# A change to a kernel

A Trainium2 kernel in raw Bass. Each change is traced through the code before it is run; then its result is given, and at the end why.

## The inputs

The reference program's inputs, by name, type and shape:

~~~text
x: float32 [3125, 256]
src: int32 [50000]
dst: int32 [50000]
edge_type_8: int32 [50000]
L0_gnn_W1: float32 [8, 256, 256]
L0_gnn_Wroot1: float32 [256, 256]
L0_gnn_b1: float32 [256]
L0_gnn_W2: float32 [8, 256, 256]
L0_gnn_Wroot2: float32 [256, 256]
L0_gnn_b2: float32 [256]
L1_gnn_W: float32 [256, 64]
L1_gnn_Wl: float32 [4, 64]
L1_gnn_Wr: float32 [4, 64]
L1_gnn_b: float32 [64]
~~~

## The kernel

This version passes the check below. Parts that the changes do not touch are left out, as marked.

~~~python
from contextlib import ExitStack
import numpy as np
import concourse.bass as bass
from concourse import mybir
F32 = mybir.dt.float32
F16 = mybir.dt.float16
I32 = mybir.dt.int32
U8 = mybir.dt.uint8
ALU = mybir.AluOpType
ACT = mybir.ActivationFunctionType
PE = mybir.EngineType.PE
DVE = mybir.EngineType.DVE
P = 128
SHIFT = 7
def build_gnn(nc, x, src, dst, etype, W1, Wroot1, b1, W2, Wroot2, b2, Wg, Wl, Wr, bg, out):
    N, D = x.shape
    E = src.shape[0]
    R = W1.shape[0]
    OD, HEADS = Wg.shape[1], Wl.shape[0]
    TILES = -(-N // P)
    TAIL = N - (TILES - 1) * P
    KH = D // P
    EP = next(p for p in range(P, 0, -1) if E % p == 0)
    EC = E // EP
    CHUNKS = -(-(E // P + TILES) // 16) * 16
    GROUPS = CHUNKS // 4
    TURNS = GROUPS // 4
    PLAIN_TURNS = 2
# ... lines 29 to 31 left out
    YC = R * D // 512
    BESIDE = {PLAIN_TURNS: ("hist", 2, 0), PLAIN_TURNS + 1: ("hist", 3, 2 * 5 * YC),
              PLAIN_TURNS + 2: ("perm", 3, 0)}
    PERM_BESIDE = 3 * 5 * YC
    assert PLAIN_TURNS + 3 == TILES // 5 and 5 * 5 * YC == EC // 4 and PERM_BESIDE % 4 == 0
    HC = TILES * R
    TW = OD + HEADS
    AW = D + HEADS
    EPS_LN, EPS_ROW, SLOPE = 1e-5, 1e-12, 0.2
    y_dram = nc.dram_tensor("y_rows", (TILES * P * R, D), F32, kind="Internal").ap()
    tab_dram = nc.dram_tensor("attention_rows", (TILES * P, TW), F32, kind="Internal").ap()
    y_tiles = y_dram.rearrange("(t p r) d -> p t (r d)", p=P, r=R)
    tab_tiles = tab_dram.rearrange("(t p) c -> p t c", p=P)
    with ExitStack() as ctx:
        def sb(name, shape, dt):
            return ctx.enter_context(nc.sbuf_tensor(name, shape, dt))
        def sem(name):
            return ctx.enter_context(nc.semaphore(name))
        bank = [ctx.enter_context(nc.psum_tensor(f"bank{i}", [P, 512], F32)) for i in range(6)]
        turn16 = [ctx.enter_context(nc.psum_tensor(f"turn16_{i}", [P, 1024], F16)) for i in range(2)]
        root_ps, turn_ps, count_ps, hist_ps = bank[2:6]
        perm_ps = [t[:, :].bitcast(F32) for t in turn16]
        iota16 = sb("iota16", [P, 512], F16)
        iota4 = sb("iota4", [P, P, 4], F16)
        lane_no = sb("lane_no", [P, 1], F32)
        ident = sb("ident", [P, P], F32)
        ident16 = sb("ident16", [P, P], F16)
        before = sb("before", [P, P], F32)
        ones = sb("ones", [P, P], F32)
        zeros16 = sb("zeros16", [P, CHUNKS], F16)
        eps_col = sb("eps_col", [P, 1], F32)
        bias1 = sb("bias1", [P, D], F32)
        bias2 = sb("bias2", [P, D], F32)
        biasg = sb("biasg", [P, OD], F32)
        xb = sb("xb", [P, TILES * D], F32)
        acc = sb("acc", [P, TILES * AW], F32)
        feed = sb("feed", [P, 5, D], F32)
        hT = sb("hT", [P, 5, D], F32)
        w_sb = sb("w_sb", [P, KH, R * D], F32)
        wroot_sb = sb("wroot_sb", [P, KH, D], F32)
        stats = sb("stats", [P, TILES, 6], F32)
        mv = sb("mv", [P, TILES, 2], F32)
        rstd = sb("rstd", [P, TILES], F32)
        rcnt = sb("rcnt", [P, HC], F32)
        wg_sb = sb("wg_sb", [P, KH, OD], F32)
        head_w = sb("head_w", [OD, OD + 2 * HEADS], F32)
        x1T = sb("x1T", [OD, 5, P], F32)
        tabst = sb("tabst", [P, TILES, TW], F32)
        el_tab = sb("el_tab", [P, TILES * HEADS], F32)
# ... lines 81 to 85 left out
        tile_f, pos, tile_rel = (lists[:, k, :] for k in range(3, 6))
        run = lists[:, 6:8, :]
# ... lines 88 to 91 left out
        cend = sb("cend", [P, TILES], F32)
        start = sb("start", [P, TILES], F32)
        tid_f = sb("tid_f", [1, CHUNKS], F32)
# ... lines 95 to 129 left out
        zbuf = sb("zbuf", [P, 4, 4, HEADS], F32)
        trash = sb("trash", [P, 4, R], F32)
        expo = rows[:, :, :].rearrange("p s d -> p (s d)")
        x_in, e_in, b_in = sem("x_in"), sem("e_in"), sem("b_in")
        w1_in, w2_in, wg_in = sem("w1_in"), sem("w2_in"), sem("wg_in")
        pool_const, const_done = sem("pool_const"), sem("const_done")
        dve_link = sem("dve_link")
        stats_done, sqrt_done = sem("stats_done"), sem("sqrt_done")
        normed = sem("normed")
        fed, turned, hT_done = sem("fed"), sem("turned"), sem("hT_done")
# ... lines 140 to 150 left out
        idx_placed, pool_passed = sem("idx_placed"), sem("pool_passed")
# ... lines 152 to 156 left out
        x1_prod, x1_out, tab_prod, tab_out = sem("x1_prod"), sem("x1_out"), sem("tab_prod"), sem("tab_out")
# ... lines 158 to 163 left out
        def at_least(eng, s, value):
            if not (isinstance(value, int) and value <= 0):
                eng.wait_ge(s, value)
        def turns(eng, step, lag, count=GROUPS, ring=4, peel=0):
            first = peel or (2 if lag >= 2 else 1)
            for i in range(first):
                for q in range(ring):
                    step(i, q)
            with eng.Fori(first, count // ring) as i:
                for q in range(ring):
                    step(i, q)
            for q in range(lag):
                step(count // ring, q)
        def item(i, q, lag, count=GROUPS, ring=4):
            i2, q2 = i + (q - lag) // ring, (q - lag) % ring
            there = not isinstance(i, int) or 0 <= ring * i2 + q2 < count
            return there, ring * i2 + q2, i2, q2
        def tile_ids(engine, o, g):
# ... lines 182 to 184 left out
            return ids
        def node_tile(t, width=D):
            return bass.ds(t * width, width)
        def block_numbers(q, n, blocks, first):
            at = first + (q * YC + n) * blocks
            return range(at, at + blocks)
        block = ctx.enter_context(nc.Block())
        @block.sync
        def _(sp):
            sp.dma_start(dst_i[:, :], dst.rearrange("(p c) -> p c", p=EP)).then_inc(e_in, 16)
            sp.dma_start(src_i[:, :], src.rearrange("(p c) -> p c", p=EP)).then_inc(e_in, 16)
            sp.dma_start(et_i[:, :], etype.rearrange("(p c) -> p c", p=EP)).then_inc(e_in, 16)
            sp.wait_ge(const_done, 1)
            sp.dma_start(xb[:, 0:(TILES - 1) * D].rearrange("p (t d) -> p t d", d=D),
                         x[0:(TILES - 1) * P, :].rearrange("(t p) d -> p t d", p=P)).then_inc(x_in, 16)
            sp.dma_start(xb[0:TAIL, (TILES - 1) * D:], x[(TILES - 1) * P:, :]).then_inc(x_in, 16)
            def load_weights(W, Wroot, done):
                for k in range(KH):
                    sp.dma_start(w_sb[:, k, :].rearrange("p (r e) -> p r e", r=R),
                                 W[:, k * P:(k + 1) * P, :].rearrange("r p e -> p r e")).then_inc(done, 16)
                sp.dma_start(wroot_sb[:, :, :], Wroot.rearrange("(k p) e -> p k e", p=P)).then_inc(done, 16)
            load_weights(W1, Wroot1, w1_in)
            sp.dma_start(bias1[:, :], b1.unsqueeze(0).broadcast_to([P, D])).then_inc(b_in, 16)
            sp.dma_start(bias2[:, :], b2.unsqueeze(0).broadcast_to([P, D])).then_inc(b_in, 16)
            sp.dma_start(biasg[:, :], bg.unsqueeze(0).broadcast_to([P, OD])).then_inc(b_in, 16)
            sp.dma_start(wg_sb[:, :, :], Wg.rearrange("(k p) e -> p k e", p=P)).then_inc(wg_in, 16)
            with nc.allow_non_contiguous_dma(reason="two 64 x 4 matrices, turned"):
                sp.dma_start(head_w[:, OD:OD + HEADS], Wr.rearrange("h o -> o h")).then_inc(wg_in, 16)
                sp.dma_start(head_w[:, OD + HEADS:], Wl.rearrange("h o -> o h")).then_inc(wg_in, 16)
            def store_y(layer):
                with sp.Fori(0, TILES) as t:
                    for n in range(YC):
                        sp.wait_ge(y_out, (t + layer * TILES) * YC + n + 1)
                        sp.dma_start(y_tiles[:, bass.ds(t, 1), n * 512:(n + 1) * 512],
                                     ystage[:, n:n + 1, :]).then_inc(y_stored[n], 16)
            store_y(0)
            sp.wait_ge(root_prod, TILES)
            load_weights(W2, Wroot2, w2_in)
            sp.wait_ge(added1, CHUNKS)
            store_y(1)
            for n in range(5):
                sp.wait_ge(tab_out, (n + 1) * TILES // 5)
                part = slice(n * TILES // 5, (n + 1) * TILES // 5)
                sp.dma_start(tab_tiles[:, part, :], tabst[:, part, :]).then_inc(tab_stored, 16)
            for t in range(0, TILES, 5):
                sp.wait_ge(out_done, t // 5 + 1)
                last = t + 5 >= TILES
                full = TILES - 1 - t if last else 5
                sp.dma_start(out[t * P:(t + full) * P, :].rearrange("(t p) d -> p t d", p=P),
                             xb[:, t * D:(t + full) * D].rearrange("p (t d) -> p t d", d=D)).then_inc(out_stored, 16)
                if last:
                    sp.dma_start(out[(TILES - 1) * P:, :], xb[0:TAIL, (TILES - 1) * D:]).then_inc(out_stored, 16)
            sp.wait_ge(out_stored, 16 * (-(-TILES // 5) + 1))
        @block.gpsimd
        def _(pool):
            pool.iota(iota16[:, :], [[1, 512]], base=0, channel_multiplier=0,
                      allow_small_or_imprecise_dtypes=True).then_inc(pool_const, 1)
            pool.iota(iota4[:, :, :], [[1, P], [0, 4]], base=0, channel_multiplier=0,
                      allow_small_or_imprecise_dtypes=True).then_inc(pool_const, 1)
            pool.iota(lane_no[:, :], [[1, 1]], base=0, channel_multiplier=1,
                      allow_small_or_imprecise_dtypes=True).then_inc(pool_const, 1)
            def feed_tiles(phase):
                def step(i, q):
                    t = 5 * i + q
                    if phase != 1:
                        pool.wait_ge(normed, t + 1 + phase // 2 * TILES)
                    at_least(pool, turned, t - 4 + phase * TILES)
                    pool.tensor_copy(feed[:, q, :], acc[:, node_tile(t)]).then_inc(fed, 1)
                turns(pool, step, 0, TILES, 5)
            def gather(layer, o, table, ring, used):
                def place(q, g):
                    pool.tensor_copy(idx_ring[:, 4 * q:4 * q + 4], o.idx[:, bass.ds(4 * g, 4)]).then_inc(idx_placed, 1)
                def step(i, q):
                    g = 8 * i + q
                    at_least(pool, used, g - 3)
                    pool.wait_ge(idx_placed, g + 1 + layer * (GROUPS + 1))
                    pool.sem_inc(pool_passed, 1)
                    for u in range(4):
                        if u == 2:
                            place((q + 1) % 8, g + 1)
                        s = 4 * (q % 4) + u
                        pool.indirect_dma_start(
                            out=ring[:, s, :], out_offset=None, in_=table,
                            in_offset=bass.IndirectOffsetOnAxis(ap=idx_ring[:, 4 * q + u:4 * q + u + 1], axis=0),
                        ).then_inc(landed[s], 16)
                place(0, 0)
                turns(pool, step, 0, GROUPS, 8)
            feed_tiles(0)
            pool.wait_ge(order_done, 1)
            for n in range(YC):
                pool.wait_ge(y_stored[n], 16 * TILES)
            gather(0, by_dst, y_dram, rows, summed1)
            pool.wait_ge(added1, CHUNKS)
            feed_tiles(1)
            for n in range(YC):
                pool.wait_ge(y_stored[n], 32 * TILES)
            gather(1, by_dst, y_dram, rows, summed2)
            feed_tiles(2)
            pool.wait_ge(order_done, 2)
            pool.wait_ge(tab_stored, 80)
            gather(2, by_src, tab_dram, arows, rhs_done)
            for n in range(5):
                pool.wait_ge(plus_done, n + 1)
                xs = xb[:, 5 * n * D:5 * (n + 1) * D]
                pool.tensor_tensor(xs, xs, expo[:, (n % 2) * 5 * D:(n % 2 + 1) * 5 * D], ALU.add).then_inc(out_done, 1)
        @block.tensor
        def _(pe):
            def turn_tile(i, q, phase):
                there, t, _, tq = item(i, q, 0, TILES, 5)
                if there:
                    pe.wait_ge(fed, t + 1 + phase * TILES)
                    at_least(pe, hT_done, t + phase * TILES)
                    for k in range(KH):
                        last = pe.transpose(turn_ps[:, k * P:(k + 1) * P], feed[:, tq, k * P:(k + 1) * P], ident[:, :])
                    last.then_inc(turned, 1)
            def product_tile(i, q, layer, beside=None):
                there, t, _, tq = item(i, q, 1, TILES, 5)
                if there:
                    pe.wait_ge(hT_done, t + 1 + layer * TILES)
                    for n in range(YC):
                        at_least(pe, y_out, (t + layer * TILES) * YC + n - 1)
                        for k in range(KH):
                            last = pe.matmul(bank[n % 2][:, :], hT[:, tq, k * P:(k + 1) * P],
                                             w_sb[:, k, n * 512:(n + 1) * 512], start=(k == 0), stop=(k == KH - 1))
                        last.then_inc(y_prod, 1)
                        if beside:
                            beside(n)
                    at_least(pe, root_out, t + layer * TILES)
                    for k in range(KH):
                        last = pe.matmul(root_ps[:, 0:D], hT[:, tq, k * P:(k + 1) * P], wroot_sb[:, k, :],
                                         start=(k == 0), stop=(k == KH - 1))
                    last.then_inc(root_prod, 1)
# ... lines 317 to 331 left out
            def open_sum(ps, width):
                pe.matmul(ps[:, 0:width], zeros16[:, 0:P], zeros16[:, 0:width], start=True, stop=False,
                          skip_group_check=True)
            def sum_counts(n):
                pe.wait_ge(counts_ready, n + 1)
                at_least(pe, counts_read, n)
                pe.matmul(count_ps[:, 0:TILES], ones[0:EP, :], n_in[:, :], start=True, stop=True)
                pe.matmul(count_ps[:, TILES:2 * TILES], before[0:EP, :], n_in[:, :],
                          start=True, stop=True).then_inc(counts_summed, 1)
            pe.wait_ge(const_done, 1)
            sum_counts(0)
            pe.wait_ge(w1_in, 16 * (KH + 1))
            def layer1(i, q):
                turn_tile(i, q, 0)
                product_tile(i, q, 0)
            for q in range(5):
                layer1(0, q)
            with pe.Fori(1, PLAIN_TURNS) as i:
                for q in range(5):
                    layer1(i, q)
            for i, (kind, blocks, first) in BESIDE.items():
                if first == 0:
                    if kind == "hist":
                        open_sum(hist_ps, HC)
                    else:
                        open_sum(perm_ps[0], CHUNKS)
                        open_sum(perm_ps[1], CHUNKS)
                def beside(q, n):
                    for c4 in block_numbers(q, n, blocks, first):
                        (histogram if kind == "hist" else permute)(c4, c4 % 4)
# ... lines 362 to 405 left out
            def layer2(i, q):
                turn_tile(i, q, 1)
                product_tile(i, q, 1)
# ... lines 409 to 417 left out
            def step2(i, q):
                there, g, gi, gq = item(i, q, 1)
                if there:
                    sum_rows(g, gi, gq, 1, hot2, added2, summed2)
                    permute(g + GROUPS, gq)
            turns(pe, step2, 1)
            pe.wait_ge(wg_in, 48)
            def table_rows(i, q):
                turn_tile(i, q, 2)
                there, t, _, tq = item(i, q, 1, TILES, 5)
                if there:
                    pe.wait_ge(hT_done, t + 1 + 2 * TILES)
                    at_least(pe, x1_out, t)
                    for k in range(KH):
                        last = pe.matmul(bank[0][0:OD, 0:P], wg_sb[:, k, :], hT[:, tq, k * P:(k + 1) * P],
                                         start=(k == 0), stop=(k == KH - 1))
                    last.then_inc(x1_prod, 1)
                there, t, _, tq = item(i, q, 2, TILES, 5)
                if there:
                    pe.wait_ge(x1_out, t + 1)
                    at_least(pe, tab_out, t)
                    pe.matmul(bank[1][:, 0:TW + HEADS], x1T[:, tq, :], head_w[:, :],
                              start=True, stop=True).then_inc(tab_prod, 1)
            turns(pe, table_rows, 2, TILES, 5)
            pe.wait_ge(tab_out, TILES)
            pe.wait_ge(order_done, 2)
            def step3(i, q):
                there, g, gi, gq = item(i, q, 4)
                if there:
                    pe.wait_ge(rhs_done, g + 1)
                    pe.wait_ge(hot3_w, g + 1)
                    for u in range(4):
                        s = 4 * gq + u
                        at_least(pe, added3, 4 * (g - 1) + u + 1)
                        last = pe.matmul(bank[u][:, 0:AW], hot[:, s, :], arhs[:, s, :], start=True, stop=True)
                        last.then_inc(summed3, 1)
                there, g, _, gq = item(i, q, 1)
                if there:
                    look_up(g, gq, tile_ids(PE, by_src, g), el_tab, HEADS, hotT3, z_done, looked3)
                there, g, _, gq = item(i, q, 0)
                if there:
                    turn_hot(g, gq, hot3, hotT3, turnT3)
            turns(pe, step3, 4)
        @block.scalar
        def _(act):
            def square_roots(n):
                act.wait_ge(stats_done, n + 1)
                act.activation(rstd[:, :], mv[:, :, 1], ACT.Sqrt, bias=eps_col[:, 0:1]).then_inc(sqrt_done, 1)
            def turned_out(i, q, phase):
                there, t, _, tq = item(i, q, 0, TILES, 5)
                if there:
                    act.wait_ge(turned, t + 1 + phase * TILES)
                    if phase < 2:
                        at_least(act, root_prod, t - 4 + phase * TILES)
                    else:
                        at_least(act, x1_prod, t - 4)
                    act.activation(hT[:, tq, :], turn_ps[:, 0:D], ACT.Relu).then_inc(hT_done, 1)
            def pieces_out(i, q, layer, beside=None):
                there, t, _, tq = item(i, q, 1, TILES, 5)
                if there:
                    for n in range(YC):
                        act.wait_ge(y_prod, (t + layer * TILES) * YC + n + 1)
                        at_least(act, y_stored[n], 16 * (t + layer * TILES))
                        act.activation(ystage[:, n, :], bank[n % 2][:, :], ACT.Copy).then_inc(y_out, 1)
                        if beside:
                            beside(n)
                    act.wait_ge(root_prod, t + 1 + layer * TILES)
                    act.activation(acc[:, node_tile(t)], root_ps[:, 0:D], ACT.Copy).then_inc(root_out, 1)
            def high_lanes(g, b, o, before_):
                act.wait_ge(perm_lane, g + before_ + 1)
                for u in range(4):
                    last = act.activation(lanes_hi[:, b, :, u], lanes[:, b, :, u], ACT.Copy,
                                          scale=o.hi[:, bass.ds(4 * g + u, 1)])
                last.then_inc(perm_hi, 1)
            act.wait_ge(const_done, 1)
            square_roots(0)
            def layer1(i, q):
                turned_out(i, q, 0)
                pieces_out(i, q, 0)
            for q in range(5):
                layer1(0, q)
            with act.Fori(1, PLAIN_TURNS + 2) as i:
                for q in range(5):
                    layer1(i, q)
            _, blocks, first = BESIDE[PLAIN_TURNS + 2]
            def beside(q, n):
                for c4 in block_numbers(q, n, blocks, first):
                    high_lanes(c4, c4 % 4, by_dst, 0)
# ... lines 506 to 512 left out
            def hot_turned(g, gq, turned_, used):
                act.wait_ge(turned_, g + 1)
                at_least(act, used, g - 1)
                return act.activation(hotT[:, gq % 2, :], turn16[gq % 2][:, 0:512], ACT.Copy)
# ... lines 517 to 529 left out
            def layer2(i, q):
                turned_out(i, q, 1)
                pieces_out(i, q, 1)
            turns(act, layer2, 1, TILES, 5)
            turns(act, lambda i, q: high_lanes(4 * i + q, q, by_src, GROUPS), 0)
            square_roots(1)
            def table_rows(i, q):
                turned_out(i, q, 2)
                there, t, _, tq = item(i, q, 1, TILES, 5)
                if there:
                    act.wait_ge(x1_prod, t + 1)
                    at_least(act, tab_prod, t - 4)
                    act.activation(x1T[:, tq, :], bank[0][0:OD, 0:P], ACT.Copy).then_inc(x1_out, 1)
            turns(act, table_rows, 1, TILES, 5, 2)
            def step3(i, q):
                there, g, _, gq = item(i, q, 2)
                if there:
                    act.wait_ge(z_done, g + 1)
                    at_least(act, summed3, 4 * (g - 3))
                    act.activation(arhs[:, 4 * gq:4 * gq + 4, D:AW], zbuf[:, gq, :, :], ACT.Exp).then_inc(e_done, 1)
                    act.activation(hot[:, 4 * gq:4 * gq + 4, :], hot16[:, 4 * gq:4 * gq + 4, :],
                                   ACT.Copy).then_inc(hot3_w, 1)
                there, g, _, gq = item(i, q, 0)
                if there:
                    hot_turned(g, gq, turnT3, looked3).then_inc(hotT3, 1)
            turns(act, step3, 2)
            for n in range(5):
# ... lines 557 to 563 left out
                act.wait_ge(below, 2 * n + 2)
                act.activation(e5, e5, ACT.Copy, bias=-1.0).then_inc(exp_done, 1)
        @block.vector
        def _(dve):
            linked = [0]
            def link(ins):
                linked[0] += 1
                ins.then_inc(dve_link, 1)
                dve.wait_ge(dve_link, linked[0])
            def norm_tiles(n):
                with dve.Fori(0, TILES) as t:
                    dve.bn_stats(stats[:, bass.ds(t, 1), :].rearrange("p a b -> p (a b)"), xb[:, node_tile(t)])
                link(dve.drain())
                for t in range(TILES):
                    dve.bn_aggr(mv[:, t, :], stats[:, t, :])
                link(dve.drain())
                dve.nop().then_inc(stats_done, 1)
                dve.wait_ge(sqrt_done, n + 1)
                link(dve.reciprocal(rstd[:, :], rstd[:, :]))
                with dve.Fori(0, TILES) as t:
                    dve.tensor_scalar(acc[:, node_tile(t)], xb[:, node_tile(t)],
                                      mv[:, bass.ds(t, 1), 0:1].rearrange("p a b -> p (a b)"),
                                      rstd[:, bass.ds(t, 1)], ALU.subtract, ALU.mult).then_inc(normed, 1)
            real = slice(0, EC)
            def conv_row():
                link(dve.scalar_tensor_tensor(out=tmp_i[:, real], in0=src_i[:, :], scalar=float(R), in1=et_i[:, :],
                                              op0=ALU.mult, op1=ALU.add))
                return tmp_i[:, real]
            def count(n, o, key, payload):
                link(dve.tensor_scalar(tmp_i[:, real], key, SHIFT, None, ALU.arith_shift_right))
                link(dve.tensor_copy(tile_f[:, real], tmp_i[:, real]))
                at_least(dve, counts_summed, n)
                for k in range(TILES):
                    dve.tensor_scalar(o.member[:, k, :], tile_f[:, :], float(k), None, ALU.is_equal, ALU.add,
                                      accum_out=n_in[:, k:k + 1])
                link(dve.drain())
                dve.nop().then_inc(counts_ready, 1)
                link(dve.tensor_scalar(low_i[:, real], key, P - 1, None, ALU.bitwise_and))
                if n == 0:
                    link(dve.tensor_copy(low16[:, real], low_i[:, real]))
                    link(dve.scalar_tensor_tensor(out=tile_rel[:, real], in0=tile_f[:, real], scalar=float(R),
                                                  in1=et_i[:, :], op0=ALU.mult, op1=ALU.add))
                row = payload()
                link(dve.tensor_scalar(tmp2_i[:, real], row, 4, None, ALU.arith_shift_right))
                link(dve.tensor_copy(o.hi[:, real], tmp2_i[:, real]))
                link(dve.tensor_scalar(tmp2_i[:, real], row, 15, None, ALU.bitwise_and))
                link(dve.scalar_tensor_tensor(out=pos[:, real], in0=tmp2_i[:, real], scalar=float(P),
                                              in1=low_i[:, real], op0=ALU.mult, op1=ALU.add))
                link(dve.tensor_scalar(o.lo[:, real], pos[:, real], 1.0, None, ALU.add))
            def place(n, o):
                dve.wait_ge(counts_summed, n + 1)
                link(dve.tensor_scalar(tot_i[:, :], count_ps[:, 0:TILES], float(P - 1), None, ALU.add))
                link(dve.tensor_scalar(tot_i[:, :], tot_i[:, :], SHIFT, None, ALU.arith_shift_right))
                link(dve.tensor_copy(nch[:, :], tot_i[:, :]))
                link(dve.tensor_tensor_scan(cend[:, :], nch[:, :], zeros16[:, 0:TILES], 0.0, ALU.add, ALU.add))
                link(dve.tensor_tensor(start[:, :], cend[:, :], nch[:, :], ALU.subtract))
                link(dve.scalar_tensor_tensor(out=start[:, :], in0=start[:, :], scalar=float(P),
                                              in1=count_ps[:, TILES:2 * TILES], op0=ALU.mult, op1=ALU.add))
                dve.nop().then_inc(counts_read, 1)
                link(dve.tensor_scalar(start[:, :], start[:, :], -1.0, None, ALU.add))
                link(dve.memset(pos[:, :], -1.0))
                link(dve.memset(tid_f[:, :], 0.0))
                for k in range(TILES):
                    link(dve.tensor_tensor_scan(run[:, k % 2, :], o.member[:, k, :], zeros16[0:EP, :],
                                                start[0:EP, k:k + 1], ALU.add, ALU.add))
                    link(dve.copy_predicated(pos[:, :], o.member[:, k, :], run[:, k % 2, :]))
                    link(dve.scalar_tensor_tensor(out=tid_f[:, :], in0=iota16[0:1, 0:CHUNKS], scalar=cend[0:1, k:k + 1],
                                                  in1=tid_f[:, :], op0=ALU.is_ge, op1=ALU.add))
                link(dve.tensor_scalar(o.tid[:, :], tid_f[:, :], float(TILES - 1), None, ALU.min))
                link(dve.tensor_copy(tmp_i[:, :], pos[:, :]))
                link(dve.tensor_scalar(tmp2_i[:, :], tmp_i[:, :], SHIFT, None, ALU.arith_shift_right))
                link(dve.tensor_copy(o.chunk[:, :], tmp2_i[:, :]))
                link(dve.tensor_scalar(tmp2_i[:, :], tmp_i[:, :], P - 1, None, ALU.bitwise_and))
                link(dve.tensor_copy(o.lane[:, :], tmp2_i[:, :]))
            def four(columns, g):
                return columns[:, bass.ds(4 * g, 4)].unsqueeze(1).broadcast_to([EP, P, 4])
            def columns(g, b, o, before_):
                at_least(dve, perm_used, g + before_ - 3)
                dve.tensor_tensor(lanes[:, b, :, :], iota4[0:EP, :, :], four(o.lane, g),
                                  ALU.is_equal).then_inc(perm_lane, 1)
                for u in range(4):
                    dve.tensor_scalar(wide[:, 4 * b + u, :], iota16[0:EP, 0:CHUNKS], o.chunk[:, bass.ds(4 * g + u, 1)],
                                      None, ALU.is_equal)
                dve.wait_ge(perm_lane, g + before_ + 1)
                dve.tensor_tensor(lanes_lo[:, b, :, :], lanes[:, b, :, :], four(o.lo, g),
                                  ALU.mult).then_inc(perm_ready, 1)
            def finish_order(o, n):
                dve.wait_ge(perm_used, GROUPS * (n + 1))
                hi, lo = perm_ps[0][:, 0:CHUNKS], perm_ps[1][:, 0:CHUNKS]
                link(dve.tensor_scalar(slot_i[:, :], lo, -1.0, 0.0, ALU.add, ALU.max))
                link(dve.tensor_scalar(slot2_i[:, :], slot_i[:, :], SHIFT, None, ALU.arith_shift_right))
                link(dve.scalar_tensor_tensor(out=o.idx[:, 0:CHUNKS], in0=hi, scalar=16.0, in1=slot2_i[:, :],
                                              op0=ALU.mult, op1=ALU.add))
                link(dve.tensor_scalar(empty[:, :], lo, 0.0, None, ALU.is_equal))
                link(dve.tensor_scalar(slot2_i[:, :], slot_i[:, :], P - 1, None, ALU.bitwise_and))
                link(dve.scalar_tensor_tensor(out=o.loc[:, :], in0=empty[:, :], scalar=-float(P), in1=slot2_i[:, :],
                                              op0=ALU.mult, op1=ALU.add))
                if n == 0:
                    link(dve.tensor_scalar(slot2_i[:, :], o.idx[:, 0:CHUNKS], R - 1, None, ALU.bitwise_and))
                    link(dve.tensor_copy(et_f[:, :], slot2_i[:, :]))
                dve.nop().then_inc(order_done, 1)
# ... lines 665 to 676 left out
            link(dve.tensor_scalar(before[:, :], iota16[:, 0:P], lane_no[:, 0:1], None, ALU.is_gt))
            link(dve.tensor_scalar(head_w[:, 0:OD], iota16[0:OD, 0:OD], lane_no[0:OD, 0:1], None, ALU.is_equal))
            dve.nop().then_inc(const_done, 1)
            dve.wait_ge(e_in, 48)
            count(0, by_dst, dst_i[:, :], conv_row)
            dve.wait_ge(x_in, 32)
            norm_tiles(0)
            place(0, by_dst)
            dve.wait_ge(b_in, 48)
            def hist_block(i, b):
                g = 4 * i + b
                at_least(dve, hist_used, g - 3)
                dve.tensor_tensor(lanes[:, b, :, :], iota4[0:EP, :, :], four(low16, g), ALU.is_equal)
                for u in range(4):
                    last = dve.tensor_scalar(wide[:, 4 * b + u, 0:HC], iota16[0:EP, 0:HC],
                                             tile_rel[:, bass.ds(4 * g + u, 1)], None, ALU.is_equal)
                last.then_inc(hist_ready, 1)
# ... lines 694 to 706 left out
            def add_sum(g, u, ids, source, added, target, width):
                at_least(dve, added, 4 * g + u)
                to = target[:, node_tile(ids[u], width)]
                dve.tensor_tensor(to, source, to, ALU.add).then_inc(added, 1)
            def conv_sum(gq, u):
                return bank[2 * (gq % 2) + u // 2][:, (u % 2) * D:(u % 2 + 1) * D]
# ... lines 713 to 737 left out
            dve.wait_ge(added1, CHUNKS)
            count(1, by_src, src_i[:, :], lambda: dst_i[:, :])
            place(1, by_src)
            with dve.Fori(0, TILES) as t:
                dve.tensor_tensor(xb[:, node_tile(t)], xb[:, node_tile(t)], bias2[:, :], ALU.add)
            link(dve.drain())
            def root2(i, q):
                t = 5 * i + q
                dve.wait_ge(root_out, t + 1 + TILES)
                dve.tensor_tensor(xb[:, node_tile(t)], acc[:, node_tile(t)], xb[:, node_tile(t)], ALU.add)
            turns(dve, root2, 0, TILES, 5)
            link(dve.drain())
            def step2(i, q):
                here, g, _, gq = item(i, q, 0)
                there2, g2, _, gq2 = item(i, q, 2)
                if there2:
                    ids = tile_ids(DVE, by_dst, g2)
                if here:
                    at_least(dve, summed2, g - 3)
                if there2:
                    dve.wait_ge(summed2, g2 + 1)
                for u in range(4):
                    if here:
                        last = dve.tensor_scalar(hot[:, 4 * gq + u, :], iota16[:, 0:P],
                                                 by_dst.loc[:, bass.ds(4 * g + u, 1)],
                                                 weight[:, bass.ds(4 * g + u, 1)], ALU.is_equal, ALU.mult)
                        if u == 3:
                            last.then_inc(hot2, 1)
                    if there2:
                        add_sum(g2, u, ids, conv_sum(gq2, u), added2, xb, D)
                if here:
                    columns(g, gq, by_src, GROUPS)
            turns(dve, step2, 2)
            dve.wait_ge(added2, CHUNKS)
            norm_tiles(1)
            finish_order(by_src, 1)
            def table_rows(i, q):
                t = 5 * i + q
                dve.wait_ge(tab_prod, t + 1)
                dve.tensor_copy(tabst[:, bass.ds(t, 1), :].rearrange("p a c -> p (a c)"), bank[1][:, 0:TW])
                dve.tensor_copy(el_tab[:, node_tile(t, HEADS)], bank[1][:, TW:TW + HEADS]).then_inc(tab_out, 1)
            turns(dve, table_rows, 0, TILES, 5)
            dve.wait_ge(fed, 3 * TILES)
            link(dve.memset(acc[:, :], 0.0))
            def scores(g, gi, gq):
                for u in range(4):
                    dve.wait_ge(landed[4 * gq + u], 16 * (gi + 1 + 2 * TURNS))
                dve.wait_ge(looked3, g + 1)
                at_least(dve, e_done, g - 3)
                dve.tensor_tensor(zbuf[:, gq, :, :],
                                  bank[4 + gq % 2][:, 0:4 * HEADS].rearrange("p (u h) -> p u h", u=4),
                                  arows[:, 4 * gq:4 * gq + 4, OD:TW], ALU.add).then_inc(z_sum, 1)
                dve.wait_ge(z_sum, g + 1)
                zf = zbuf[:, gq, :, :].rearrange("p u h -> p (u h)")
                dve.scalar_tensor_tensor(out=zf, in0=zf, scalar=SLOPE, in1=zf, op0=ALU.mult,
                                         op1=ALU.max).then_inc(z_done, 1)
            def step3(i, q):
                here, g, _, gq = item(i, q, 0)
                there2, g2, gi2, gq2 = item(i, q, 2)
                there3, g3, _, gq3 = item(i, q, 3)
                there5, g5, _, gq5 = item(i, q, 5)
                if there5:
                    ids = tile_ids(DVE, by_src, g5)
                if here:
                    at_least(dve, hot3_w, g - 3)
                for u in range(4):
                    if here:
                        ins = dve.tensor_scalar(hot16[:, 4 * gq + u, :], iota16[:, 0:P],
                                                by_src.loc[:, bass.ds(4 * g + u, 1)], None, ALU.is_equal)
                        if u == 3:
                            ins.then_inc(hot3, 1)
                    if there5:
                        dve.wait_ge(summed3, 4 * g5 + u + 1)
                        add_sum(g5, u, ids, bank[u][:, 0:AW], added3, acc, AW)
                    if there3:
                        s = 4 * gq3 + u
                        dve.wait_ge(e_done, g3 + 1)
                        ins = dve.tensor_tensor(
                            arhs[:, s, 0:D].rearrange("p (h o) -> p h o", h=HEADS),
                            arows[:, s, 0:OD].unsqueeze(1).broadcast_to([P, HEADS, OD]),
                            arhs[:, s, D:AW].unsqueeze(2).broadcast_to([P, HEADS, OD]), ALU.mult)
                        if u == 3:
                            ins.then_inc(rhs_done, 1)
                    if there2 and u == 1:
                        scores(g2, gi2, gq2)
# ... lines 823 to 842 left out
_INS = ["x", "src", "dst", "edge_type_8", "L0_gnn_W1", "L0_gnn_Wroot1", "L0_gnn_b1", "L0_gnn_W2", "L0_gnn_Wroot2",
        "L0_gnn_b2", "L1_gnn_W", "L1_gnn_Wl", "L1_gnn_Wr", "L1_gnn_b"]
def kernel(**inputs):
# ... lines 846 to 849 left out
    for name in _INS:
        a = np.ascontiguousarray(inputs[name])
        arrays[f"in_{name}"] = a
        args.append(nc.dram_tensor(f"in_{name}", a.shape, mybir.dt.from_np(a.dtype), kind="ExternalInput").ap())
    shape = inputs["x"].shape
    args.append(nc.dram_tensor("out_0", shape, F32, kind="ExternalOutput").ap())
# ... lines 856 to 859 left out
~~~

## The check

Each version is built for the chip and then run in the instruction-level simulator with its race detector on. The run must end, and the outputs must be finite and agree with the reference within bounds. A version can fail by a data race, a semaphore race, a deadlock, NaN or inf, wrong values, a read of memory that it has not written, or a refusal by the build. The simulator fills memory that was never written with NaN and refuses most reads of bytes that still belong to an earlier tile. The race detector takes semaphore waits and drains, with what follows from them, as order. Queue order serves between TensorE's matmuls and transposes, except in the row-tile case below; on another engine it does not order a compute instruction's write after an earlier compute instruction's read, whatever the distance. It also counts as data races, when nothing orders them, two engines on one PSUM bank and 32-partition quadrant, reads included; two matmuls from different row tiles of one tiling mode into one bank and quadrant; and two Pool instructions in which different Q7 cores both read or both write the same 16 partitions, the cores being counted from each operand's start partition. A wait on an engine's compute instruction covers its earlier compute instructions. Most reads of SBUF or PSUM bytes last written under another tensor's name are refused, padding included.

## Change 1, to the kernel above

~~~diff
--- before.py
+++ after.py
@@ -50,6 +50,7 @@
         bank = [ctx.enter_context(nc.psum_tensor(f"bank{i}", [P, 512], F32)) for i in range(6)]
         turn16 = [ctx.enter_context(nc.psum_tensor(f"turn16_{i}", [P, 1024], F16)) for i in range(2)]
         root_ps, turn_ps, count_ps, hist_ps = bank[2:6]
+        x1_ps, tab_ps = (bank[0], bank[1]), (bank[2], bank[4])
         perm_ps = [t[:, :].bitcast(F32) for t in turn16]
         iota16 = sb("iota16", [P, 512], F16)
         iota4 = sb("iota4", [P, P, 4], F16)
@@ -71,6 +72,7 @@
         wroot_sb = sb("wroot_sb", [P, KH, D], F32)
         stats = sb("stats", [P, TILES, 6], F32)
         mv = sb("mv", [P, TILES, 2], F32)
+        warm = sb("warm", [P, 1], F32)
         rstd = sb("rstd", [P, TILES], F32)
         rcnt = sb("rcnt", [P, HC], F32)
         wg_sb = sb("wg_sb", [P, KH, OD], F32)
@@ -191,19 +193,22 @@
         block = ctx.enter_context(nc.Block())
         @block.sync
         def _(sp):
+            def load_x(first, last):
+                sp.dma_start(xb[:, first * D:last * D].rearrange("p (t d) -> p t d", d=D),
+                             x[first * P:last * P, :].rearrange("(t p) d -> p t d", p=P)).then_inc(x_in, 16)
+            load_x(0, 5)
             sp.dma_start(dst_i[:, :], dst.rearrange("(p c) -> p c", p=EP)).then_inc(e_in, 16)
             sp.dma_start(src_i[:, :], src.rearrange("(p c) -> p c", p=EP)).then_inc(e_in, 16)
             sp.dma_start(et_i[:, :], etype.rearrange("(p c) -> p c", p=EP)).then_inc(e_in, 16)
-            sp.wait_ge(const_done, 1)
-            sp.dma_start(xb[:, 0:(TILES - 1) * D].rearrange("p (t d) -> p t d", d=D),
-                         x[0:(TILES - 1) * P, :].rearrange("(t p) d -> p t d", p=P)).then_inc(x_in, 16)
-            sp.dma_start(xb[0:TAIL, (TILES - 1) * D:], x[(TILES - 1) * P:, :]).then_inc(x_in, 16)
             def load_weights(W, Wroot, done):
                 for k in range(KH):
                     sp.dma_start(w_sb[:, k, :].rearrange("p (r e) -> p r e", r=R),
                                  W[:, k * P:(k + 1) * P, :].rearrange("r p e -> p r e")).then_inc(done, 16)
                 sp.dma_start(wroot_sb[:, :, :], Wroot.rearrange("(k p) e -> p k e", p=P)).then_inc(done, 16)
             load_weights(W1, Wroot1, w1_in)
+            sp.wait_ge(const_done, 1)
+            load_x(5, TILES - 1)
+            sp.dma_start(xb[0:TAIL, (TILES - 1) * D:], x[(TILES - 1) * P:, :]).then_inc(x_in, 16)
             sp.dma_start(bias1[:, :], b1.unsqueeze(0).broadcast_to([P, D])).then_inc(b_in, 16)
             sp.dma_start(bias2[:, :], b2.unsqueeze(0).broadcast_to([P, D])).then_inc(b_in, 16)
             sp.dma_start(biasg[:, :], bg.unsqueeze(0).broadcast_to([P, OD])).then_inc(b_in, 16)
@@ -246,8 +251,8 @@
             def feed_tiles(phase):
                 def step(i, q):
                     t = 5 * i + q
-                    if phase != 1:
-                        pool.wait_ge(normed, t + 1 + phase // 2 * TILES)
+                    if phase == 0:
+                        pool.wait_ge(normed, t + 1)
                     at_least(pool, turned, t - 4 + phase * TILES)
                     pool.tensor_copy(feed[:, q, :], acc[:, node_tile(t)]).then_inc(fed, 1)
                 turns(pool, step, 0, TILES, 5)
@@ -279,7 +284,6 @@
             for n in range(YC):
                 pool.wait_ge(y_stored[n], 32 * TILES)
             gather(1, by_dst, y_dram, rows, summed2)
-            feed_tiles(2)
             pool.wait_ge(order_done, 2)
             pool.wait_ge(tab_stored, 80)
             gather(2, by_src, tab_dram, arows, rhs_done)
@@ -339,13 +343,14 @@
                 pe.matmul(count_ps[:, TILES:2 * TILES], before[0:EP, :], n_in[:, :],
                           start=True, stop=True).then_inc(counts_summed, 1)
             pe.wait_ge(const_done, 1)
-            sum_counts(0)
             pe.wait_ge(w1_in, 16 * (KH + 1))
             def layer1(i, q):
                 turn_tile(i, q, 0)
                 product_tile(i, q, 0)
             for q in range(5):
                 layer1(0, q)
+                if q == 2:
+                    sum_counts(0)
             with pe.Fori(1, PLAIN_TURNS) as i:
                 for q in range(5):
                     layer1(i, q)
@@ -427,16 +432,16 @@
                 there, t, _, tq = item(i, q, 1, TILES, 5)
                 if there:
                     pe.wait_ge(hT_done, t + 1 + 2 * TILES)
-                    at_least(pe, x1_out, t)
+                    at_least(pe, x1_out, t if tq == 0 else t - 1)
                     for k in range(KH):
-                        last = pe.matmul(bank[0][0:OD, 0:P], wg_sb[:, k, :], hT[:, tq, k * P:(k + 1) * P],
+                        last = pe.matmul(x1_ps[tq % 2][0:OD, 0:P], wg_sb[:, k, :], hT[:, tq, k * P:(k + 1) * P],
                                          start=(k == 0), stop=(k == KH - 1))
                     last.then_inc(x1_prod, 1)
                 there, t, _, tq = item(i, q, 2, TILES, 5)
                 if there:
                     pe.wait_ge(x1_out, t + 1)
-                    at_least(pe, tab_out, t)
-                    pe.matmul(bank[1][:, 0:TW + HEADS], x1T[:, tq, :], head_w[:, :],
+                    at_least(pe, tab_out, t if tq == 0 else t - 1)
+                    pe.matmul(tab_ps[tq % 2][:, 0:TW + HEADS], x1T[:, tq, :], head_w[:, :],
                               start=True, stop=True).then_inc(tab_prod, 1)
             turns(pe, table_rows, 2, TILES, 5)
             pe.wait_ge(tab_out, TILES)
@@ -460,9 +465,10 @@
             turns(pe, step3, 4)
         @block.scalar
         def _(act):
-            def square_roots(n):
+            def square_roots(n, first, last):
                 act.wait_ge(stats_done, n + 1)
-                act.activation(rstd[:, :], mv[:, :, 1], ACT.Sqrt, bias=eps_col[:, 0:1]).then_inc(sqrt_done, 1)
+                act.activation(rstd[:, first:last], mv[:, first:last, 1], ACT.Sqrt,
+                               bias=eps_col[:, 0:1]).then_inc(sqrt_done, 1)
             def turned_out(i, q, phase):
                 there, t, _, tq = item(i, q, 0, TILES, 5)
                 if there:
@@ -476,11 +482,11 @@
                 there, t, _, tq = item(i, q, 1, TILES, 5)
                 if there:
                     for n in range(YC):
+                        if beside:
+                            beside(n)
                         act.wait_ge(y_prod, (t + layer * TILES) * YC + n + 1)
                         at_least(act, y_stored[n], 16 * (t + layer * TILES))
                         act.activation(ystage[:, n, :], bank[n % 2][:, :], ACT.Copy).then_inc(y_out, 1)
-                        if beside:
-                            beside(n)
                     act.wait_ge(root_prod, t + 1 + layer * TILES)
                     act.activation(acc[:, node_tile(t)], root_ps[:, 0:D], ACT.Copy).then_inc(root_out, 1)
             def high_lanes(g, b, o, before_):
@@ -490,12 +496,15 @@
                                           scale=o.hi[:, bass.ds(4 * g + u, 1)])
                 last.then_inc(perm_hi, 1)
             act.wait_ge(const_done, 1)
-            square_roots(0)
+            act.activation(warm[:, :], eps_col[:, :], ACT.Sqrt)
+            square_roots(0, 0, 5)
             def layer1(i, q):
                 turned_out(i, q, 0)
                 pieces_out(i, q, 0)
             for q in range(5):
                 layer1(0, q)
+                if q == 2:
+                    square_roots(1, 5, TILES)
             with act.Fori(1, PLAIN_TURNS + 2) as i:
                 for q in range(5):
                     layer1(i, q)
@@ -532,15 +541,31 @@
                 pieces_out(i, q, 1)
             turns(act, layer2, 1, TILES, 5)
             turns(act, lambda i, q: high_lanes(4 * i + q, q, by_src, GROUPS), 0)
-            square_roots(1)
+            square_roots(2, 0, 5)
             def table_rows(i, q):
                 turned_out(i, q, 2)
                 there, t, _, tq = item(i, q, 1, TILES, 5)
                 if there:
                     act.wait_ge(x1_prod, t + 1)
                     at_least(act, tab_prod, t - 4)
-                    act.activation(x1T[:, tq, :], bank[0][0:OD, 0:P], ACT.Copy).then_inc(x1_out, 1)
-            turns(act, table_rows, 1, TILES, 5, 2)
+                    act.activation(x1T[:, tq, :], x1_ps[tq % 2][0:OD, 0:P], ACT.Copy).then_inc(x1_out, 1)
+                there, t, _, tq = item(i, q, 2, TILES, 5)
+                if there:
+                    act.wait_ge(tab_prod, t + 1)
+                    act.activation(tabst[:, bass.ds(t, 1), :].rearrange("p a c -> p (a c)"),
+                                   tab_ps[tq % 2][:, 0:TW], ACT.Copy)
+                    act.activation(el_tab[:, node_tile(t, HEADS)], tab_ps[tq % 2][:, TW:TW + HEADS],
+                                   ACT.Copy).then_inc(tab_out, 1)
+            for q in range(5):
+                table_rows(0, q)
+            square_roots(3, 5, TILES)
+            for q in range(5):
+                table_rows(1, q)
+            with act.Fori(2, TILES // 5) as i:
+                for q in range(5):
+                    table_rows(i, q)
+            table_rows(TILES // 5, 0)
+            table_rows(TILES // 5, 1)
             def step3(i, q):
                 there, g, _, gq = item(i, q, 2)
                 if there:
@@ -570,20 +595,32 @@
                 linked[0] += 1
                 ins.then_inc(dve_link, 1)
                 dve.wait_ge(dve_link, linked[0])
-            def norm_tiles(n):
-                with dve.Fori(0, TILES) as t:
-                    dve.bn_stats(stats[:, bass.ds(t, 1), :].rearrange("p a b -> p (a b)"), xb[:, node_tile(t)])
+            def norm_tiles(n, first, last, place_):
+                with dve.Fori(first // 5, last // 5) as i:
+                    for q in range(5):
+                        t = 5 * i + q
+                        dve.bn_stats(stats[:, bass.ds(t, 1), :].rearrange("p a b -> p (a b)"), xb[:, node_tile(t)])
                 link(dve.drain())
-                for t in range(TILES):
+                for t in range(first, last):
                     dve.bn_aggr(mv[:, t, :], stats[:, t, :])
                 link(dve.drain())
                 dve.nop().then_inc(stats_done, 1)
                 dve.wait_ge(sqrt_done, n + 1)
-                link(dve.reciprocal(rstd[:, :], rstd[:, :]))
-                with dve.Fori(0, TILES) as t:
-                    dve.tensor_scalar(acc[:, node_tile(t)], xb[:, node_tile(t)],
+                link(dve.reciprocal(rstd[:, first:last], rstd[:, first:last]))
+                def normalise(i, q):
+                    t = 5 * i + q
+                    to, signal = place_(t, q)
+                    dve.tensor_scalar(to, xb[:, node_tile(t)],
                                       mv[:, bass.ds(t, 1), 0:1].rearrange("p a b -> p (a b)"),
-                                      rstd[:, bass.ds(t, 1)], ALU.subtract, ALU.mult).then_inc(normed, 1)
+                                      rstd[:, bass.ds(t, 1)], ALU.subtract, ALU.mult).then_inc(signal, 1)
+                with dve.Fori(first // 5, last // 5) as i:
+                    for q in range(5):
+                        normalise(i, q)
+            def to_acc(t, q):
+                return acc[:, node_tile(t)], normed
+            def to_feed(t, q):
+                dve.wait_ge(turned, t - 4 + 2 * TILES)
+                return feed[:, q, :], fed
             real = slice(0, EC)
             def conv_row():
                 link(dve.scalar_tensor_tensor(out=tmp_i[:, real], in0=src_i[:, :], scalar=float(R), in1=et_i[:, :],
@@ -623,12 +660,29 @@
                 link(dve.tensor_scalar(start[:, :], start[:, :], -1.0, None, ALU.add))
                 link(dve.memset(pos[:, :], -1.0))
                 link(dve.memset(tid_f[:, :], 0.0))
+                base = linked[0]
+                def scan(k):
+                    if k >= 2:
+                        dve.wait_ge(dve_link, base + 3 * k - 3)
+                    linked[0] += 1
+                    dve.tensor_tensor_scan(run[:, k % 2, :], o.member[:, k, :], zeros16[0:EP, :],
+                                           start[0:EP, k:k + 1], ALU.add, ALU.add).then_inc(dve_link, 1)
+                scan(0)
                 for k in range(TILES):
-                    link(dve.tensor_tensor_scan(run[:, k % 2, :], o.member[:, k, :], zeros16[0:EP, :],
-                                                start[0:EP, k:k + 1], ALU.add, ALU.add))
-                    link(dve.copy_predicated(pos[:, :], o.member[:, k, :], run[:, k % 2, :]))
-                    link(dve.scalar_tensor_tensor(out=tid_f[:, :], in0=iota16[0:1, 0:CHUNKS], scalar=cend[0:1, k:k + 1],
-                                                  in1=tid_f[:, :], op0=ALU.is_ge, op1=ALU.add))
+                    if k + 1 < TILES:
+                        scan(k + 1)
+                    else:
+                        linked[0] += 1
+                        dve.nop().then_inc(dve_link, 1)
+                    dve.wait_ge(dve_link, base + max(3 * k - 1, 1))
+                    linked[0] += 1
+                    dve.copy_predicated(pos[:, :], o.member[:, k, :], run[:, k % 2, :]).then_inc(dve_link, 1)
+                    if k:
+                        dve.wait_ge(dve_link, base + 3 * k + 1)
+                    linked[0] += 1
+                    dve.scalar_tensor_tensor(out=tid_f[:, :], in0=iota16[0:1, 0:CHUNKS], scalar=cend[0:1, k:k + 1],
+                                             in1=tid_f[:, :], op0=ALU.is_ge, op1=ALU.add).then_inc(dve_link, 1)
+                dve.wait_ge(dve_link, linked[0])
                 link(dve.tensor_scalar(o.tid[:, :], tid_f[:, :], float(TILES - 1), None, ALU.min))
                 link(dve.tensor_copy(tmp_i[:, :], pos[:, :]))
                 link(dve.tensor_scalar(tmp2_i[:, :], tmp_i[:, :], SHIFT, None, ALU.arith_shift_right))
@@ -677,10 +731,12 @@
             link(dve.tensor_scalar(before[:, :], iota16[:, 0:P], lane_no[:, 0:1], None, ALU.is_gt))
             link(dve.tensor_scalar(head_w[:, 0:OD], iota16[0:OD, 0:OD], lane_no[0:OD, 0:1], None, ALU.is_equal))
             dve.nop().then_inc(const_done, 1)
+            dve.wait_ge(x_in, 16)
+            norm_tiles(0, 0, 5, to_acc)
             dve.wait_ge(e_in, 48)
             count(0, by_dst, dst_i[:, :], conv_row)
-            dve.wait_ge(x_in, 32)
-            norm_tiles(0)
+            dve.wait_ge(x_in, 48)
+            norm_tiles(1, 5, TILES, to_acc)
             place(0, by_dst)
             dve.wait_ge(b_in, 48)
             def hist_block(i, b):
@@ -738,8 +794,10 @@
             dve.wait_ge(added1, CHUNKS)
             count(1, by_src, src_i[:, :], lambda: dst_i[:, :])
             place(1, by_src)
-            with dve.Fori(0, TILES) as t:
-                dve.tensor_tensor(xb[:, node_tile(t)], xb[:, node_tile(t)], bias2[:, :], ALU.add)
+            with dve.Fori(0, TILES // 5) as i:
+                for q in range(5):
+                    at_tile = xb[:, node_tile(5 * i + q)]
+                    dve.tensor_tensor(at_tile, at_tile, bias2[:, :], ALU.add)
             link(dve.drain())
             def root2(i, q):
                 t = 5 * i + q
@@ -747,6 +805,7 @@
                 dve.tensor_tensor(xb[:, node_tile(t)], acc[:, node_tile(t)], xb[:, node_tile(t)], ALU.add)
             turns(dve, root2, 0, TILES, 5)
             link(dve.drain())
+            link(dve.memset(acc[:, :], 0.0))
             def step2(i, q):
                 here, g, _, gq = item(i, q, 0)
                 there2, g2, _, gq2 = item(i, q, 2)
@@ -769,16 +828,9 @@
                     columns(g, gq, by_src, GROUPS)
             turns(dve, step2, 2)
             dve.wait_ge(added2, CHUNKS)
-            norm_tiles(1)
+            norm_tiles(2, 0, 5, to_feed)
+            norm_tiles(3, 5, TILES, to_feed)
             finish_order(by_src, 1)
-            def table_rows(i, q):
-                t = 5 * i + q
-                dve.wait_ge(tab_prod, t + 1)
-                dve.tensor_copy(tabst[:, bass.ds(t, 1), :].rearrange("p a c -> p (a c)"), bank[1][:, 0:TW])
-                dve.tensor_copy(el_tab[:, node_tile(t, HEADS)], bank[1][:, TW:TW + HEADS]).then_inc(tab_out, 1)
-            turns(dve, table_rows, 0, TILES, 5)
-            dve.wait_ge(fed, 3 * TILES)
-            link(dve.memset(acc[:, :], 0.0))
             def scores(g, gi, gq):
                 for u in range(4):
                     dve.wait_ge(landed[4 * gq + u], 16 * (gi + 1 + 2 * TURNS))
~~~

### Trace

1. Hunks in diff order.
- PSUM aliases: `x1_ps` is banks 0 and 1, `tab_ps` is banks 2 and 4. New `warm` [P,1].
- sync: `load_x(0, 5)` goes first, before `const_done`; W1 loads precede the wait; `load_x(5, TILES - 1)` and the tail follow it. `x_in` now totals 48.
- gpsimd: `feed_tiles(2)` is gone.
- tensor: `sum_counts(0)` moves after q=2; the table rows alternate banks.
- scalar: `square_roots` is split in four; `beside(n)` precedes the copy; the `tabst` and `el_tab` copies move here.
- vector: `norm_tiles` is split and may write `feed`; the scan in `place` is pipelined on `dve_link`; the waits on `x_in` are 16 and 48; the bias loop is unrolled; the `acc` memset moves ahead of `step2`.

2. PSUM reuse in table rows. x1 tile t=0 uses bank 0, t=1 bank 1, t=4 bank 0, t=5 (tq=0) bank 0 again. At t=5 the wait is `x1_out` >= 5, so tile 4 has been read. At t=6 (bank 1) it is >= 5, covering tile 3, the previous bank 1 user. At t=2 it is >= 1, covering tile 0. `tab_ps` follows the same pattern with `tab_out`. Earlier users of banks 0 to 3 are the layer 2 sums, read before `added2` reaches CHUNKS; DVE waits for that before writing `feed`, and PE depends on `fed`. Bank 4's printed previous reader is `place(1)`, also earlier on DVE and linked. Later matmuls in step 3 follow `pe.wait_ge(tab_out, TILES)`. No conflict found here.

3. Can the table pipeline stall? At step s ACT produces `hT` s, then `x1_out` for s-1, then `tab_out` for s-2. PE at step s asks for at most `x1_out` of s-2 before x1 s-1, and `x1_out` of s-1 before the table of s-2. With tq=0 it asks for `tab_out` of s-3. ACT delivers each without a later PE item. `square_roots(3, 5, TILES)` comes after ACT's step 4, needing tab_prod through t=2; PE reaches those from the first five fed tiles, which DVE writes before `stats_done` 4. The cycle is open.

4. `feed` now comes from DVE. At t=0, `turned >= 2*TILES - 4` covers slot 0's last tile, TILES-5 of phase 1. At t=5 the value 2*TILES+1 covers tile 0. Could DVE's `fed` increments mix with Pool's? The last of layer 2's root products precedes DVE's last `root_out` wait in `root2`, and that product follows Pool's last `fed`. Ordered.

5. The `acc` memset: `root2` waits for `root_out` up to 2*TILES, so ACT's writes and Pool's phase 1 reads are past; `link(dve.drain())` closes DVE's own reads. The later normalisation targets `feed`, leaving `acc` zero for step 3.

6. `square_roots` and `rstd`: call 0 writes columns 0:5, call 1 writes 5:TILES, each after its own `stats_done`. Reuse by call 2 follows a drain that closes the earlier DVE reads. `warm` reads `eps_col` after `const_done` and is not read. ACT at q=2 waits for `stats_done` 2; DVE's `count(0)` needs no PE result, so that arrives. PE then runs `sum_counts(0)`, needed only by `place`.

7. `beside` before the copy on ACT: for n, the lanes are 3n to 3n+2. Lane 3n+2 needs `perm_used` 3n-1, so PE blocks through 3n-2, which belong to `beside(n-1)` on PE. PE needs for that ACT's lanes of n-1 and product n-1, both earlier. It advances; the body of `permute` is left out.

8. `x_in`. DVE does `dve.wait_ge(x_in, 16)` then `norm_tiles(0, 0, 5, to_acc)`, whose `bn_stats` reads `xb` tiles 0 to 4. Which increments can supply 16? `load_x(0, 5)` adds 16 and is issued first. SP then waits only for `const_done`, which DVE raises before its wait, and issues `load_x(5, TILES - 1)` and the tail load, each adding 16 to `x_in`. No line makes SP wait for the first load. All three can be in flight together.

9. Does issue order help? The Trainium skill, in its page on DMA, says completion is not FIFO per issuing engine, and that each of up to 16 engines posts its own +1 (with HWDGE posting the unused remainder immediately). The tail load is on TAIL partitions and its k may be below 16, in which case some increments arrive at once. So 16 can be, say, 10 from the first load and 6 from the others. The same page warns of exactly two in-flight DMAs sharing one semaphore. The old code waited only for 32, the total of `x_in`; the new 48 is a total too, but 16 is not. The W1 loads between them signal `w1_in`, and SP does not wait on that. The wait is ambiguous.

10. Is the early load otherwise safe? Whatever sets the padded rows of `xb` is in left-out lines 665 to 676; whether it touches tiles 0 to 4 cannot be told.

11. The pipelined scan. Numbers after `base`: scan(0) 1; scan(k+1) 3k+2; copy k 3k+3; `tid_f` k 3k+4. At k=0 the wait 1 covers scan(0). At k=1 scan(2) waits 3 (copy 0 done, `run[0]` free), copy 1 waits 2 (scan 1), tid 1 waits 4. At k=2: 6, 5, 7. Sound in the middle.

12. Last k=TILES-1: instead of a scan, `dve.nop().then_inc(dve_link, 1)` with no wait. Copy k then waits 3k-1 only, scan k's number, while copy k-1 is number 3k. So two writes of `pos` have no wait between them. Moreover the last wait observed is 3k-2, and scan k, copy k-1 and tid k-1 may be pending. The skill's PSUM page says a nop is a sequencer instruction whose increment can fire before earlier work completes. The nop's +1 could therefore meet 3k-1 in place of scan k. This is a second wait that different increments can meet.

13. Weighing. Bank reuse, feed handover and the new ACT order close by their waits. Two semaphore faults remain; the `x_in` one comes first, at the first new DVE wait, and needs no particular schedule to be unordered. The stale read of `xb` behind it is the consequence of the same ambiguity. The forecast is a semaphore race at `x_in` 16; the doubt is whether the detector takes the loads of one queue as ordered.

Verdict before the run: it fails with a semaphore race (chance of passing: 14 in 100).

### Result

The version failed with a semaphore race.

~~~text
SemaphoreRace: DVE (I-7156) waits for semaphore $100 x_in >= 16, which can be met by SP (I-52) (incremented it to 16) and also by SP (I-60) (incremented it to 32): on hardware the wait may pass after either.
~~~

## Trying a fix

Step 8 found it: `I-52` is `load_x(0, 5)`, `I-60` a later `x_in` load that nothing orders behind it. SP must wait for `x_in` 16 before `load_x(5, TILES - 1)`; no new semaphore is needed. Step 12's early nop on `dve_link` gets a wait too.

~~~diff
--- before.py
+++ after.py
@@ -208,4 +208,5 @@
             load_weights(W1, Wroot1, w1_in)
             sp.wait_ge(const_done, 1)
+            sp.wait_ge(x_in, 16)
             load_x(5, TILES - 1)
             sp.dma_start(xb[0:TAIL, (TILES - 1) * D:], x[(TILES - 1) * P:, :]).then_inc(x_in, 16)
@@ -673,4 +674,5 @@
                         scan(k + 1)
                     else:
+                        dve.wait_ge(dve_link, linked[0])
                         linked[0] += 1
                         dve.nop().then_inc(dve_link, 1)
~~~

Both later `x_in` loads now follow the 16 increments that DVE counts, and 48 remains the total. In `place`, the nop follows every earlier link, including the previous write of `pos`, and the numbers stay the same. SP's new wait depends only on its own first load, so it closes no cycle. The left-out padding of `xb` and `permute` could still hide a second fault. Chance of passing: 77 in 100.

The patched version failed with a data race.

~~~text
RaceCondition: Single-core race (core 0)
WRITE(idx_ring) without proper synchronization with prior op WRITE(idx_ring) which is Pool instruction #1098, but this WRITE is only synchronized with Pool instructions through #1093.
Prior Instruction I-1017 :  PL TensorCopy out=[dt.int32@idx_ring_set:[[32, 128], [1, 4]]] in=[dt.int32@dst_idx_set:R[Pool_tmp_1024][[420, 128], [1, 4]]]  update:S[idx_placed]++1
Current Instruction I-1036 :  PL TensorCopy wait:S[tab_stored]>=80 out=[dt.int32@idx_ring_set:[[32, 128], [1, 4]]] in=[dt.int32@src_idx_set:[[420, 128], [1, 4]]]  update:S[idx_placed]++1
~~~

### A second try, on top of the first

The `x_in` fault is gone; another that it hid now shows. The message says that Pool #1098, writing `idx_ring`, is unordered with a later write: Pool is known only through #1093. In `gather`, the last `place((q + 1) % 8, g + 1)` of layer 1 writes slot 0 at `g + 1` = `GROUPS`, and no step waits for it. `place(0, 0)` of gather 2 rewrites that slot. Removing `feed_tiles(2)` set it off: its waits on `turned` had followed later Pool copies. Waiting for `tab_stored` 80 covers less. Each gather makes 1 + `GROUPS` placements, so `layer * (GROUPS + 1)` on `idx_placed` counts all earlier ones. The wait belongs before `place(0, 0)`, where the same slot is reused at both layer changes.

~~~diff
--- before.py
+++ after.py
@@ -274,4 +274,5 @@
                             in_offset=bass.IndirectOffsetOnAxis(ap=idx_ring[:, 4 * q + u:4 * q + u + 1], axis=0),
                         ).then_inc(landed[s], 16)
+                at_least(pool, idx_placed, layer * (GROUPS + 1))
                 place(0, 0)
                 turns(pool, step, 0, GROUPS, 8)
~~~

The wait counts 0, `GROUPS + 1` and `2 * (GROUPS + 1)` placements, all issued earlier on Pool, so it cannot block for good and orders every earlier `idx_ring` copy. Later step waits keep their numbers. The earlier gather's index reads are ordered by the sums behind `order_done`. Another ordering that `feed_tiles(2)` gave, perhaps resting on left-out lines, remains the chief risk. Chance of passing: 80 in 100.

The patched version passed the check.

The runs confirm that both reported faults are gone; the patched version was not run on a chip. The patch cures them. It gives up an overlap: from `load_x(5, TILES - 1)` on, SP's loads wait for the first `x` load. At the layer 0 to 1 change `feed_tiles(1)` already ordered the slot. That the index reads are ordered by the sums rests on left-out lines, so only likely. No run tested the nop's wait alone.

## Why change 1 failed

The deciding rule is in the Trainium skill's DMA page: completion is not FIFO per issuing engine, and an intermediate count on a shared semaphore does not say which data has landed. The original kernel was protected because its `x_in` wait was 32, the total of two loads. By that page a chip could read stale rows too (not run).

The second fault's rule is the check's: outside TensorE, queue order is not taken as order between compute instructions, so a Pool compute instruction's write over an earlier one's needs a wait or a drain that covers it. Both copies give each Pool core the same partitions, and no run shows that a chip would misorder them. Before the change, the waits inside `feed_tiles(2)` gave that cover.

The trace in hindsight. The forecast was right. Steps 8 and 9 decided it. Step 3 is false in "`x1_out` of s-1 before the table of s-2": the wait is `t + 1` = s-1 for t = s-2, so the tile is s-2; nothing rests on it.

The doubt about one queue counting as ordered is settled by the first message. Step 12's second fault recounts correctly, but no run reported it or tested it alone; the patched version waits for `linked[0]` before the nop.

Step 1 lists the removal of `feed_tiles(2)`, yet no step asks what it ordered between two `gather` calls. The second run showed that as a fault of its own, hidden behind the first. Steps 7 and 10 lean partly on left-out lines.

To carry over. When a load is split so that a consumer can start on the first part, check whether its wait value is the total of every DMA that can be in flight on that semaphore; a partial count needs a semaphore of its own, or the later loads held back until that count is reached. When a phase is removed from an engine, check what its waits ordered between the phases on either side.
